# A change to a kernel

A Trainium2 kernel in raw Bass. Each change is traced through the code before it is run; then its result is given, and at the end why.

## The inputs

From the reference program:

~~~python
kernel_name = 'mk_perceiver_d2_seqx_r4_5ff850'
~~~

The reference program's inputs, by name, type and shape:

~~~text
x: float32 [64, 32, 256]
ctx_1024: float32 [64, 257, 256]
mask_BxSxS2_ik1: int32 [64, 32, 257]
L0_xattn_wq: float32 [256, 256]
L0_xattn_wk: float32 [256, 256]
L0_xattn_wv: float32 [256, 256]
L0_xattn_w_out: float32 [256, 256]
L0_attn_W1: float32 [256, 1536]
L0_attn_b1: float32 [1536]
L0_attn_W2: float32 [512, 256]
L0_attn_b2: float32 [256]
L0_attn_init_h: float32 [512]
L0_ffn_Wg: float32 [256, 8]
L0_ffn_W1: float32 [8, 256, 1024]
L0_ffn_b1: float32 [8, 1024]
L0_ffn_W2: float32 [8, 1024, 256]
L0_ffn_b2: float32 [8, 256]
L0_ffn_Ws1: float32 [256, 1024]
L0_ffn_bs1: float32 [1024]
L0_ffn_Ws2: float32 [1024, 256]
L0_ffn_bs2: float32 [256]
L1_xattn_wq: float32 [256, 256]
L1_xattn_bq: float32 [256]
L1_xattn_wk: float32 [256, 256]
L1_xattn_bk: float32 [256]
L1_xattn_wv: float32 [256, 256]
L1_xattn_bv: float32 [256]
L1_attn_Wq: float32 [256, 256]
L1_attn_bq: float32 [256]
L1_attn_Wk: float32 [256, 256]
L1_attn_bk: float32 [256]
L1_attn_Wv: float32 [256, 256]
L1_attn_bv: float32 [256]
L1_ffn_gate_w: float32 [16, 256]
L1_ffn_gate_bias: float32 [16]
L1_ffn_w1: float32 [16, 192, 256]
L1_ffn_w2: float32 [16, 256, 192]
L1_ffn_w3: float32 [16, 192, 256]
L1_ffn_ws1: float32 [192, 256]
L1_ffn_ws2: float32 [256, 192]
L1_ffn_ws3: float32 [192, 256]
~~~

## The kernel

This version passes the check below. Parts that the changes do not touch are left out, as marked.

~~~python
from contextlib import ExitStack
import numpy as np
import concourse.bass as bass
from concourse import mybir
F32 = mybir.dt.float32
BF16 = mybir.dt.bfloat16
F16 = mybir.dt.float16
I32 = mybir.dt.int32
U32 = mybir.dt.uint32
ALU = mybir.AluOpType
ACT = mybir.ActivationFunctionType
AX = mybir.AxisListType
P = 128
B, S, D = 64, 32, 256
SK = 257
T = B * S
C = D // P
G = 4
TG = T // G
NT = T // P
# ... lines 21 to 25 left out
E1, I1, K1 = 16, 192, 4
IH = I1 // 2
EPS = 1e-5
WS = 256.0
NS = 64.0
# ... lines 31 to 37 stand in the diff
    def at(self, n):
        return (n + self.credit + self.base) * self.unit
    def next(self):
        self.base += 1
        return self.at(0)
class Core:
    def __init__(self, nc, ctx, dram):
        self.nc, self.ctx, self.dram = nc, ctx, dram
        self.counts = []
    def sb(self, name, shape, dt=F32, ctx=None):
        if ctx is not None:
            name = f"{self.stage}_{name}"
        return (ctx or self.ctx).enter_context(self.nc.sbuf_tensor(name, shape, dt))
    def count(self, name, credit=0, unit=1):
        self.counts.append(Count(self.ctx.enter_context(self.nc.semaphore(name)), credit, unit))
        return self.counts[-1]
# ... lines 54 to 74 left out
def start(k):
    nc, d = k.nc, k.dram
    with nc.Block() as block:
        @block.sync
        def _(sp):
            for g in range(G):
                sp.dma_start(k.x[:, tiles_of(g), :], d["x"][g * TG:(g + 1) * TG, :].rearrange("(t p) d -> p t d", p=P)).then_inc(k.x_loaded[g].sem, 16)
        @block.scalar
        def _(act):
            act.dma_start(k.consts[:, :], d["consts"]).then_inc(k.consts_loaded.sem, 16)
        @block.gpsimd
        def _(pool):
            for s in k.counts:
                if s.credit:
                    pool.sem_inc(s.sem, s.credit * s.unit)
        @block.vector
        def _(dve):
            dve.memset(k.ones_row[:, :], 1.0)
            dve.memset(k.ones_h[:, :], 1.0)
            dve.memset(k.eps[:, :], EPS / NS ** 2)
# ... lines 95 to 101 left out
class Boundary:
    def __init__(self, weights, produce=None, project=None, take=None, fetch=None, prepare=None, rows=False, units=0):
        self.plain, self.split = weights
        self.produce, self.project, self.take = produce, project, take
        self.fetch, self.prepare, self.rows, self.units = fetch, prepare, rows, units
def boundary(k, b):
    nc, ps = k.nc, k.ps
    H = NT // 2
    PB, TB = 0, 2
    k.entered += 1
    e = k.entered
    with ExitStack() as ctx, nc.Block() as block:
# ... lines 114 to 130 left out
        def _(sp):
            for n, t in zip(b.split, raw):
                sp.dma_start(t[:, :, :], k.dram[n].rearrange("(c p) n -> p c n", p=P)).then_inc(k.split_loaded.sem, 16)
            for n in b.plain:
                sp.dma_start(k.w[n][:, :, :], k.dram[n].rearrange("(c p) n -> p c n", p=P)).then_inc(k.plain_loaded.sem, 16)
            if b.fetch:
                b.fetch(sp)
            if b.rows:
                for t in range(NT):
                    sp.wait_ge(k.l_low.sem, k.l_low.at(t + 1))
                    sp.dma_start(k.n_rows[t * P:(t + 1) * P, :], row[t % 4][:, :, :].rearrange("p x d -> p (x d)")).then_inc(k.l_rows[t % 4].sem, 16)
                for q in range(4):
                    sp.wait_ge(k.l_rows[q].sem, k.l_rows[q].at(NT // 4))
            sp.wait_ge(k.plain_loaded.sem, k.plain_loaded.at(len(b.plain)))
        @block.tensor
        def _(pe):
            def produce(s):
# ... lines 148 to 151 left out
            def turn(t):
                pe.wait_ge(k.l_low.sem, k.l_low.at(t + 1))
                pe.wait_ge(k.l_turned.sem, k.l_turned.at(t - 1))
                out = ps[:, TB + t % 2, 0:D].bitcast(F16)
                for x in range(2):
                    for c in range(C):
                        last = pe.transpose(out[:, (x * C + c) * P:(x * C + c + 1) * P], row[t % 4][:, x, c * P:(c + 1) * P], k.ident_h[:, :])
                last.then_inc(k.l_turn.sem, 1)
# ... lines 160 to 178 left out
        def _(act):
            if k.first:
                act.wait_ge(k.consts_loaded.sem, 16)
                act.activation(k.ident_h[:, :], k.c["ident"], ACT.Copy).then_inc(k.ident_ready.sem, 1)
# ... lines 183 to 186 left out
            def high(t):
# ... lines 188 to 191 left out
                act.activation(row[t % 4][:, 0, :], xn[t % 4][:, :], ACT.Copy).then_inc(k.l_high.sem, 1)
            def root(s):
                act.wait_ge(k.l_varied.sem, k.l_varied.at(s + 1))
                act.activation(sd[:, 2 * s:2 * s + 2], mean[:, 2 * s:2 * s + 2, 1], ACT.Sqrt, bias=k.eps[:, 0:1], scale=1 / NS ** 2).then_inc(k.l_std.sem, 1)
            def turned(t):
                act.wait_ge(k.l_turn.sem, k.l_turn.at(t + 1))
                act.activation(k.n[:, :, :, t * P:(t + 1) * P].rearrange("p x c n -> p (x c) n"),
                               ps[:, TB + t % 2, 0:D].bitcast(F16).rearrange("p (y n) -> p y n", n=P), ACT.Copy).then_inc(k.l_turned.sem, 1)
            def split_high(q):
                act.wait_ge(k.split_loaded.sem, k.split_loaded.at(len(b.split)))
                act.activation(pieces[q][1], pieces[q][0], ACT.Copy, scale=WS).then_inc(k.split_high.sem, 1)
# ... lines 203 to 286 left out
        last = pe.matmul(k.ps[:, 4 + u % 4, :], w[:, c, m * P:(m + 1) * P], x[:, c, group(g)], start=(n == 0), stop=(n == len(products) - 1))
    last.then_inc(k.projected.sem, 1)
def take_group(k, act, g, m, u, out, func, scale, bias=None):
# ... lines 290 to 292 left out
def after_attention(k, o_t, weight):
    def produce(pe, t, out):
# ... lines 295 to 298 left out
def stage_heads_and_recurrence(k):
    with ExitStack() as outer:
        weights = stage_weights(k, outer, ["L0_attn_W2", "L0_attn_b1", "L0_attn_b2", "L0_attn_init_h"], ["L0_attn_W1"])
        with ExitStack() as stage:
            produce = heads_attention(k, stage)
            boundary(k, Boundary(weights, produce=produce))
        recurrence(k)
def heads_attention(k, stage):
    nc, ps, c_ = k.nc, k.ps, k.c
    KR = SK - 1
    weights = stage_weights(k, stage, ["L0_xattn_wout_t"], ["L0_xattn_wq_t", "L0_xattn_wk_t", "L0_xattn_wv_t"])
    q_t = k.sb("q_t", [P, C, T], ctx=stage)
    o_t = k.sb("o_t", [P, C, T], ctx=stage)
# ... lines 312 to 328 left out
    with ExitStack() as ctx:
        ctx_t = [k.sb(f"ctx_t{p}", [P, C, SK], ctx=ctx) for p in range(2)]
# ... lines 331 to 334 left out
        k_t = [k.sb(f"k_t{p}", [P, C, SK], ctx=ctx) for p in range(2)]
        v = [k.sb(f"v{p}", [P, 2, D], ctx=ctx) for p in range(2)]
        q_blk = [k.sb(f"q_blk{p}", [P, C, 2 * S], ctx=ctx) for p in range(2)]
        neg_max = k.sb("neg_max", [P, 2, 4], ctx=ctx)
        sums = k.sb("sums", [P, 2, 4], ctx=ctx)
        inv = k.sb("inv", [P, 2, 4], ctx=ctx)
        probs = [k.sb(f"probs{p}", [P, 4, SK], ctx=ctx) for p in range(2)]
        pn = [k.sb(f"pn{p}", [P, 4, KR], ctx=ctx) for p in range(2)]
        p_t = k.sb("p_t", [P, 2, 512], ctx=ctx)
        o_half = k.sb("o_half", [P, C, S], ctx=ctx)
        KB, VB, TB, OB, SB = 0, 1, 2, 3, 4
# ... lines 346 to 349 left out
        with nc.Block() as block:
            @block.sync
            def _(sp):
                def fetch(i, p):
                    b = 2 * i + p
                    sp.wait_ge(k.a_centred.sem, k.a_centred.at(b - 1))
                    sp.dma_start(ctx_t[p][:, :, :], k.dram["ctx_t"][bass.ds(b, 1), :, :].rearrange("o (c p) n -> p (o c) n", p=P)).then_inc(k.a_ctx[p].sem, 16)
                    sp.wait_ge(k.a_maskb.sem, k.a_maskb.at(b - 1))
                    for r in range(4):
                        sp.dma_start(mask_i[p][r * S:(r + 1) * S, :], k.dram["mask"][bass.ds(b, 1), :, :].rearrange("o s n -> (o s) n")).then_inc(k.a_mask[p].sem, 16)
# ... lines 360 to 363 left out
            def _(pe):
# ... lines 365 to 386 left out
                def scores(i, p):
# ... lines 388 to 390 left out
                    for c in range(C):
                        for r in range(4):
                            rows = slice(r * S, (r + 1) * S)
# ... lines 394 to 396 left out
                    for c in range(C):
                        for r in range(4):
                            rows = slice(r * S, (r + 1) * S)
                            last = pe.matmul(ps[c * 64:(c + 1) * 64, SB + r, 0:SK], q_blk[p][rows, c, :], k_t[p][rows, c, :], start=False, stop=True)
                    last.then_inc(k.a_scored.sem, 1)
                def turn(i, p, r):
                    b = 2 * i + p
                    pe.wait_ge(k.a_normed.sem, k.a_normed.at(b + 1))
                    pe.wait_ge(k.a_ptcopied.sem, k.a_ptcopied.at(2 * b + r))
                    for j in range(4):
                        last = pe.transpose(ps[:, TB, j * P:(j + 1) * P], pn[p][:, j, r * P:(r + 1) * P], c_["ident"])
                    last.then_inc(k.a_pt.sem, 1)
                def weigh(i, p):
# ... lines 410 to 445 left out
            def _(act):
# ... lines 447 to 462 left out
                def softmax(i, p):
                    b = 2 * i + p
                    act.wait_ge(k.a_normed.sem, k.a_normed.at(b - 1))
                    for j in range(4):
                        if j % 2 == 0:
                            act.wait_ge(k.a_max.sem, k.a_max.at(2 * b + j // 2 + 1))
                        act.activation(probs[p][:, j, :], ps[:, SB + j, 0:SK], ACT.Exp, bias=neg_max[:, p, j:j + 1], accum_out=sums[:, p, j:j + 1]).then_inc(k.a_exp.sem, 1)
                def turned(i, p):
                    b = 2 * i + p
                    act.wait_ge(k.a_out.sem, k.a_out.at(b))
                    act.wait_ge(k.a_pt.sem, k.a_pt.at(2 * b + 2))
                    act.activation(p_t[:, 1, :], ps[:, TB, :], ACT.Copy).then_inc(k.a_ptcopied.sem, 1)
# ... lines 475 to 525 left out
            def _(dve):
# ... lines 527 to 537 left out
                def softmax(i, p):
                    b = 2 * i + p
                    dve.wait_ge(k.a_scored.sem, k.a_scored.at(b + 1))
                    for h in range(2):
                        dve.tensor_reduce(neg_max[:, p, 2 * h:2 * h + 2], ps[:, SB + 2 * h:SB + 2 * h + 2, 0:SK], AX.X, ALU.max, negate=True).then_inc(k.a_max.sem, 1)
                def normalise(i, p):
# ... lines 544 to 551 left out
                def turned(i, p):
                    b = 2 * i + p
                    dve.wait_ge(k.a_out.sem, k.a_out.at(b))
                    dve.wait_ge(k.a_pt.sem, k.a_pt.at(2 * b + 1))
                    dve.tensor_copy(p_t[:, 0, :], ps[:, TB, :]).then_inc(k.a_ptcopied.sem, 1)
# ... lines 557 to 588 left out
def recurrence(k):
    nc, ps = k.nc, k.ps
    N = 2
    with ExitStack() as ctx:
# ... lines 593 to 598 left out
        inv = [k.sb(f"ginv{p}", [P, TG], ctx=ctx) for p in range(N)]
# ... lines 600 to 605 left out
        with nc.Block() as block:
            @block.tensor
            def _(pe):
# ... lines 609 to 617 left out
                def outputs(g):
                    pe.wait_ge(k.r_scan.sem, k.r_scan.at(J * (g + 1)))
                    pe.wait_ge(k.r_added.sem, k.r_added.at(g))
                    for q in range(TG // P):
                        for j in range(J):
                            last = pe.matmul(out(g, q), hid[g % 2][:, j, q * P:(q + 1) * P], w2[:, j, :], start=(j == 0), stop=(j == J - 1))
                    last.then_inc(k.r_out.sem, 1)
# ... lines 625 to 693 left out
            def _(pool):
                for t in range(NT):
                    pool.tensor_tensor(k.x[:, t, :], k.x[:, t, :], bias2[:, 0, :], ALU.add).then_inc(k.r_biased.sem, 1)
def top8(k, dve, values, v8, i8, i8f):
    for t in range(NT):
        last = dve.max(v8[:, t, :], values[:, t, :])
# ... lines 700 to 702 left out
        last = dve.max_index(i8[:, t, :], v8[:, t, :], values[:, t, :])
# ... lines 704 to 707 left out
class Mixture:
    def __init__(self, n, experts, chosen, blocks, width, rows, hidden, depth, gated, shared_weight):
        self.n, self.E, self.K, self.blocks, self.width = n, experts, chosen, blocks, width
        self.rows, self.hidden, self.depth, self.gated, self.shared_weight = rows, hidden, depth, gated, shared_weight
        self.pieces = 1 if gated else 2
        self.tiles = T * chosen // P + experts - 1
        self.feeds = blocks * experts // NT
# ... lines 715 to 718 left out
FC = F0 // P
class Routing:
    def __init__(self, k, mix, ctx):
        self.w = k.sb("r_w", [P, mix.K, NT], ctx=ctx)
        self.choice = k.sb("r_choice", [P, NT, 8], ctx=ctx)
        self.slot = k.sb("r_slot", [P, NT, mix.K], I32, ctx=ctx)
        self.table = k.sb("r_table", [P, mix.tiles], ctx=ctx)
        self.expert = k.sb("r_expert", [P, mix.tiles], I32, ctx=ctx)
def route(k, mix, wg, wh, wl, scores, choose, r):
    nc, ps, c_ = k.nc, k.ps, k.c
    E, K, NTL = mix.E, mix.K, mix.tiles
    LB, PB, SB = 7, 6, 5
# ... lines 731 to 776 left out
        def _(act):
            scores(act)
        @block.sync
        def _(sp):
            first = mix.E * mix.blocks
            for q in range(mix.blocks):
                sp.wait_ge(k.t_wlow.sem, k.t_wlow.at(max(q - 1, 0)))
                sp.dma_start(raw[q % 2][:, :], k.dram[f"m{mix.n}_w"][first + q, :, :]).then_inc(k.t_raw[q % 2].sem, 16)
        @block.gpsimd
        def _(pool):
            first = mix.E * mix.blocks
            for q in range(mix.blocks):
                pool.wait_ge(k.t_raw[q % 2].sem, k.t_raw[q % 2].at(q // 2 + 1))
                pool.tensor_scalar(wh[:, first + q, :], raw[q % 2][:, :], WS, 1.0, ALU.mult, ALU.mult)
                pool.tensor_scalar(raw[q % 2][:, :], raw[q % 2][:, :], WS, 1.0, ALU.mult, ALU.mult).then_inc(k.t_cast.sem, 1)
                pool.wait_ge(k.t_cast.sem, k.t_cast.at(q + 1))
                pool.tensor_tensor(wl[:, first + q, :], raw[q % 2][:, :], wh[:, first + q, :], ALU.subtract).then_inc(k.t_wlow.sem, 1)
# ... lines 794 to 868 left out
def tiles(k, mix, wh, wl, up, activate, down, r=None):
    nc, ps = k.nc, k.ps
    shared = r is None
    N = NT if shared else mix.tiles
# ... lines 873 to 876 left out
    with ExitStack() as ctx, nc.Block() as block:
# ... lines 878 to 882 left out
        else:
            y = [k.sb(f"{name}_y{p}", [P, D], ctx=ctx) for p in range(2)]
            rows = [k.sb(f"rows{b}", [P, 2 * D], F16, ctx=ctx) for b in range(4)]
# ... lines 886 to 896 left out
        def all_tiles(eng, body, with_experts=False):
# ... lines 898 to 908 left out
        def _(pe):
            def turn(i, s, b):
                p = b % 2
                pe.wait_ge(k.t_rows[b].sem, k.t_rows[b].at(i + 1))
                pe.wait_ge(k.t_xcopied.sem, k.t_xcopied.at(s - 1))
                out = ps[:, XB + p, 0:D].bitcast(F16)
                for x in range(2 * C):
                    last = pe.transpose(out[:, x * P:(x + 1) * P], rows[b][:, x * P:(x + 1) * P], k.ident_h[:, :])
                last.then_inc(k.t_trans.sem, 1)
# ... lines 918 to 940 left out
        def _(act):
# ... lines 942 to 948 left out
            def body(i, s, b, ahead, e):
# ... lines 950 to 952 left out
                if shared:
                    for q, w, n in fed(i, s, b):
                        act.wait_ge(k.t_raw[w].sem, k.t_raw[w].at(n + 1))
                        high = wh[:, bass.ds(q, 1), :].rearrange("p o n -> p (o n)")
                        act.activation(high, raw[w][:, :], ACT.Copy, scale=WS).then_inc(k.t_cast.sem, 1)
                if not shared:
                    act.wait_ge(k.t_down.sem, k.t_down.at(s + 1))
                    act.wait_ge(k.t_stored[p].sem, k.t_stored[p].at(2 * i + b // 2))
                    act.activation(y[p][:, :], ps[:, YB + p, 0:D], ACT.Copy, scale=1 / (WS * HS)).then_inc(k.t_ycopied.sem, 1)
# ... lines 962 to 1007 left out
        def _(sp):
            def body(i, s, b, ahead, e):
                if shared:
                    for q, w, n in fed(i, s, b):
                        sp.wait_ge(k.t_wlow.sem, k.t_wlow.at(q - 1))
                        sp.dma_start(raw[w][:, :], k.dram[f"m{mix.n}_w"][bass.ds(q, 1), :, :].rearrange("o p n -> p (o n)")).then_inc(k.t_raw[w].sem, 16)
                else:
                    store(s, b % 2)
            def store(s, p):
                sp.wait_ge(k.t_ycopied.sem, k.t_ycopied.at(s + 1))
                sp.dma_start(k.y_rows[bass.ds(s * P, P), :], y[p][:, :]).then_inc(k.t_stored[p].sem, 16)
            all_tiles(sp, body)
            if not shared:
                for p in range(2):
                    sp.wait_ge(k.t_stored[p].sem, k.t_stored[p].at((N + 1 - p) // 2))
        @block.gpsimd
        def _(pool):
            def body(i, s, b, ahead, e):
                pool.wait_ge(k.t_trans.sem, k.t_trans.at(s - 3))
                pool.tensor_copy(idx[b][:, :], r.table[:, bass.ds(s, 1)]).then_inc(k.t_idx.sem, 1)
                pool.wait_ge(k.t_idx.sem, k.t_idx.at(2 * s + 1))
                pool.sem_inc(k.t_idx.sem, 1)
                pool.indirect_dma_start(rows[b][:, :], None, k.n_rows, bass.IndirectOffsetOnAxis(ap=idx[b][:, 0:1], axis=0)).then_inc(k.t_rows[b].sem, 16)
            if not shared:
                all_tiles(pool, body)
# ... lines 1033 to 1044 left out
        for p in range(2):
            k.t_raw[p].base += N * F // 2
    else:
        for s in (k.t_trans, k.t_xcopied):
            s.base += N
# ... lines 1050 to 1056 stand in the diff
    with ExitStack() as ctx, nc.Block() as block:
        y = [k.sb(f"c_y{p}", [P, K, D], ctx=ctx) for p in range(4)]
        if biases is not None:
            cw_t = k.sb("cw_t", [E + 1, T], ctx=ctx)
            hot = k.sb("cw_hot", [P, K, NT, E], ctx=ctx)
            cw = k.sb("cw", [P, NT, E + 1], ctx=ctx)
        @block.gpsimd
        def _(pool):
            for t in range(NT):
# ... lines 1066 to 1071 stand in the diff
                pe.wait_ge(k.m_cw.sem, k.m_cw.at(1))
                for t in range(NT):
                    last = pe.transpose(ps[0:E + 1, t // 4, (t % 4) * P:(t % 4 + 1) * P], cw[:, t, :], c_["ident"])
                last.then_inc(k.m_cwt.sem, 1)
                pe.wait_ge(k.g_weights.sem, k.g_weights.at(1))
                for s in range(NT // 2):
                    pe.wait_ge(k.g_based.sem, k.g_based.at(s - 3))
                    for t in (2 * s, 2 * s + 1):
                        last = pe.matmul(ps[:, CB + s % 4, t % 2 * D:(t % 2 + 1) * D], cw_t[:, t * P:(t + 1) * P], biases[:, :], start=True, stop=True)
                    last.then_inc(k.g_biased.sem, 1)
        @block.vector
        def _(dve):
            if biases is not None:
# ... lines 1085 to 1111 left out
    if biases is not None:
        for s, n in ((k.m_cw, 1), (k.m_cwt, 1), (k.g_weights, 1), (k.g_biased, NT // 2), (k.g_based, NT // 2)):
            s.base += n
    for p in range(4):
        k.g_load[p].base += K * NT // 4
def at_block(w, q, lo, n):
# ... lines 1118 to 1124 stand in the diff
        r = Routing(k, mix, stage)
        b1 = k.sb("b1", [P, (E0 + 1) * FC], ctx=stage)
        b2 = k.sb("b2", [E0 + 1, D], ctx=stage)
        weights = stage_weights(k, stage, [], ["L0_ffn_Wg"])
        boundary(k, Boundary(weights, rows=True))
        with ExitStack() as ctx:
            wh, wl = (k.sb(f"m_w{x}", [P, (E0 + 1) * mix.blocks, mix.width], F16, ctx=ctx) for x in "hl")
            route_first(k, mix, wh, wl, r, b1, b2)
# ... lines 1133 to 1139 left out
            def activate(act, e, h, bank, piece):
                for f in range(piece * FC // 2, (piece + 1) * FC // 2):
                    last = act.activation(h[:, f * P:(f + 1) * P], ps[:, bank + f // 4, (f % 4) * P:(f % 4 + 1) * P], ACT.Silu, scale=1 / (WS * NS),
                                          bias=b1[:, bass.ds(e * FC + f, 1)])
                return last
            def down(pe, e, hs, out):
                products = [(w, a, f) for w, a in three((wh, wl), hs) for f in range(FC)]
                for n, (w, a, f) in enumerate(products):
                    last = pe.matmul(out, a[:, f * P:(f + 1) * P], at_block(w, e * mix.blocks + 2 + f // 4, (f % 4) * D, D),
                                     start=(n == 0), stop=(n == len(products) - 1))
# ... lines 1150 to 1156 stand in the diff
        lg = k.sb("lg", [P, NT, E0], ctx=ctx)
        v8 = k.sb("v8", [P, NT, 8], ctx=ctx)
        i8 = k.sb("i8", [P, NT, 8], U32, ctx=ctx)
        ex = k.sb("ex", [P, NT, 8], ctx=ctx)
        z = k.sb("z", [P, 4, NT], ctx=ctx)
        def scores(act):
            act.wait_ge(k.m_shift.sem, k.m_shift.at(1))
            act.activation(ex[:, :, :], ex[:, :, :], ACT.Exp).then_inc(k.m_expd.sem, 1)
        def choose(dve):
# ... lines 1166 to 1171 left out
            dve.tensor_reduce(z[:, 0, :], ex[:, :, :], AX.X, ALU.add)
# ... lines 1173 to 1176 left out
            dve.reciprocal(z[:, 3, :], z[:, 1, :]).then_inc(k.m_chain.sem, 1)
# ... lines 1178 to 1180 left out
        with nc.Block() as block:
            @block.sync
            def _(sp):
                sp.dma_start(b1[:, :], k.dram["m0_b1"]).then_inc(k.m_bias.sem, 16)
# ... lines 1185 to 1195 stand in the diff
        def take(act, g, part):
# ... lines 1197 to 1213 stand in the diff
                project_group(k, pe, g, m, 5 * g + m, k.w["L1_xattn_wq"])
            return
        pe.wait_ge(k.p_taken.sem, k.p_taken.at(5 * g + 2))
        for m in range(C):
            u = 5 * g + 2 + m
            pe.wait_ge(k.p_taken.sem, k.p_taken.at(u - 3))
            for c in range(C):
                last = pe.matmul(ps[:, 4 + u % 4, :], k.w["L1_xattn_wk_t"][:, c, m * P:(m + 1) * P], q_t[:, c, group(g)], start=(c == 0), stop=(c == C - 1))
# ... lines 1222 to 1224 left out
        for c in range(C):
            last = pe.matmul(ps[0:1, 4 + u % 4, :], k.w["L1_xattn_bk"][:, 0, c:c + 1], q_t[:, c, group(g)], start=(c == 0), stop=(c == C - 1))
        last.then_inc(k.projected.sem, 1)
    def take(act, g, part):
        if part == 0:
            for m in range(C):
                take_group(k, act, g, m, 5 * g + m, q_t, ACT.Identity, 1 / (WS * NS), k.w["L1_xattn_bq"])
            return
        for m in range(C):
            take_group(k, act, g, m, 5 * g + 2 + m, qp_t, ACT.Copy, scale)
        u = 5 * g + 4
        act.wait_ge(k.projected.sem, k.projected.at(u + 1))
# ... lines 1237 to 1404 stand in the diff
    scale = D ** -0.5
    n = (k.n_h, k.n_l)
    bias = k.w["L1_attn_bv"]
    with ExitStack() as ctx:
        n_s = [[k.sb(f"c_n{p}{x}", [P, C, P], F16, ctx=ctx) for x in range(2)] for p in range(2)]
        q_s = [k.sb(f"c_q{p}", [P, C, P], ctx=ctx) for p in range(2)]
        v = [k.sb(f"c_v{p}", [P, D], ctx=ctx) for p in range(2)]
        neg_max = k.sb("c_neg_max", [P, 2], ctx=ctx)
        sums = k.sb("c_sums", [P, 2], ctx=ctx)
        inv = k.sb("c_inv", [P, 2], ctx=ctx)
        probs = [k.sb(f"c_probs{p}", [P, P], ctx=ctx) for p in range(2)]
        pn = [k.sb(f"c_pn{p}", [P, P], ctx=ctx) for p in range(2)]
        p_t = [k.sb(f"c_p_t{p}", [P, P], ctx=ctx) for p in range(2)]
        VB, SB, TB, OB = 0, 2, 4, 6
        wv = k.w["L1_attn_Wv_t"]
        with nc.Block() as block:
            @block.gpsimd
            def _(pool):
                with pool.Fori(0, NT // 2) as i:
                    for p in range(2):
# ... lines 1425 to 1428 left out
                        pool.tensor_copy(q_s[p][:, :, :], q_t[:, :, bass.ds(t * P, P)]).then_inc(k.c_static.sem, 1)
                        x = k.x[:, bass.ds(t, 1), :].rearrange("p o d -> p (o d)")
                        pool.tensor_tensor(x, x, bias[:, 0, :], ALU.add).then_inc(k.c_biased.sem, 1)
            @block.tensor
            def _(pe):
                def scores(i, p):
# ... lines 1435 to 1445 left out
                def weigh(i, p):
# ... lines 1447 to 1449 left out
                    pe.transpose(ps[:, TB + p, 0:P], pn[p][:, :], c_["ident"]).then_inc(k.c_trans.sem, 1)
# ... lines 1451 to 1453 left out
                    pe.matmul(ps[:, OB + p, 0:D], p_t[p][:, :], v[p][:, :], start=True, stop=True).then_inc(k.c_out.sem, 1)
# ... lines 1455 to 1465 left out
            def _(act):
                with act.Fori(0, NT // 2) as i:
                    for p in range(2):
# ... lines 1469 to 1471 left out
                        act.activation(v[p][:, :], ps[:, VB + p, 0:D], ACT.Copy, scale=1 / (WS * NS)).then_inc(k.c_vcopied.sem, 1)
                        act.wait_ge(k.c_max.sem, k.c_max.at(2 * (t + 1)))
                        act.wait_ge(k.c_normed.sem, k.c_normed.at(t - 1))
                        act.activation(probs[p][:, :], ps[:, SB + p, 0:P], ACT.Exp, scale=scale, bias=neg_max[:, p:p + 1], accum_out=sums[:, p:p + 1]).then_inc(k.c_exp.sem, 1)
            @block.vector
            def _(dve):
                with dve.Fori(0, NT // 2) as i:
                    for p in range(2):
                        t = 2 * i + p
                        dve.wait_ge(k.c_scored.sem, k.c_scored.at(t + 1))
                        dve.tensor_reduce(neg_max[:, p:p + 1], ps[:, SB + p, 0:P], AX.X, ALU.max, negate=True).then_inc(k.c_max.sem, 1)
                        dve.wait_ge(k.c_max.sem, k.c_max.at(2 * t + 1))
                        dve.tensor_scalar(neg_max[:, p:p + 1], neg_max[:, p:p + 1], scale, None, ALU.mult).then_inc(k.c_max.sem, 1)
                        dve.wait_ge(k.c_exp.sem, k.c_exp.at(t + 1))
                        dve.reciprocal(inv[:, p:p + 1], sums[:, p:p + 1]).then_inc(k.c_inv.sem, 1)
                        dve.wait_ge(k.c_inv.sem, k.c_inv.at(t + 1))
                        dve.wait_ge(k.c_trans.sem, k.c_trans.at(t - 1))
                        dve.tensor_scalar(pn[p][:, :], probs[p][:, :], inv[:, p:p + 1], None, ALU.mult).then_inc(k.c_normed.sem, 1)
                        dve.wait_ge(k.c_out.sem, k.c_out.at(t - 1))
                        dve.wait_ge(k.c_trans.sem, k.c_trans.at(t + 1))
                        dve.tensor_copy(p_t[p][:, :], ps[:, TB + p, 0:P]).then_inc(k.c_tcopied.sem, 1)
# ... lines 1493 to 1495 left out
                        dve.tensor_tensor(x, x, ps[:, OB + p, 0:D], ALU.add).then_inc(k.c_taken.sem, 1)
def stage_second_mixture(k):
    nc, ps = k.nc, k.ps
    mix = MIX1
# ... lines 1500 to 1503 left out
        boundary(k, Boundary(weights, rows=True))
# ... lines 1505 to 1526 left out
def route_second(k, mix, wh, wl, r):
    nc, ps, c_ = k.nc, k.ps, k.c
    NG, EG = 4, E1 // 4
    gate_bias = k.w["L1_ffn_gate_bias"]
    with ExitStack() as ctx:
        sc = k.sb("sc", [P, NT, E1], ctx=ctx)
        sb = k.sb("sbias", [P, NT, NG, EG], ctx=ctx)
# ... lines 1534 to 1541 left out
        def scores(act):
            act.wait_ge(k.m_logits.sem, k.m_logits.at(1))
            act.activation(sc[:, :, :].rearrange("p t e -> p (t e)"), ps[:, 7, 0:NT * E1], ACT.Sigmoid, scale=1 / (WS * NS)).then_inc(k.m_expd.sem, 1)
        def choose(dve):
# ... lines 1546 to 1569 left out
            dve.tensor_reduce(allowed[:, :, :], ranks[2], AX.X, ALU.add).then_inc(k.m_chain.sem, 1)
# ... lines 1571 to 1588 left out
            dve.tensor_reduce(z[:, 0, :], r.w[:, :, :].rearrange("p k t -> p t k"), AX.X, ALU.add).then_inc(k.m_chain.sem, 1)
# ... lines 1590 to 1592 left out
            dve.reciprocal(z[:, 1, :], z[:, 0, :]).then_inc(k.m_chain.sem, 1)
# ... lines 1594 to 1596 left out
def build(nc, dram):
    with ExitStack() as ctx:
        k = Core(nc, ctx, dram)
        k.ps = ctx.enter_context(nc.psum_tensor("ps", [P, 8, 512], F32))
# ... lines 1601 to 1604 left out
        k.c, at = {}, 0
# ... lines 1606 to 1608 left out
        k.ones_row = k.sb("ones_row", [1, SK])
# ... lines 1610 to 1693 left out
        k.t_idx = k.count("t_idx")
        k.t_cast = k.count("t_cast", 2)
        k.t_wlow = k.count("t_wlow", 2)
        k.t_gated = k.count("t_gated")
# ... lines 1698 to 1706 stand in the diff
        k.b_ocopied = k.count("b_ocopied", 2)
        k.b_oturned = k.count("b_oturned", 2)
        k.b_max = k.count("b_max")
        k.b_inv = k.count("b_inv")
# ... lines 1711 to 1721 left out
        k.consts_loaded = k.count("consts_loaded", unit=16)
        k.plain_loaded = k.count("plain_loaded", unit=16)
        k.split_loaded = k.count("split_loaded", unit=16)
        k.out_stored = k.count("out_stored", unit=16)
        k.a_last = k.count("a_last", unit=16)
        k.m_bias = k.count("m_bias", unit=16)
        k.a_ctx = [k.count(f"a_ctx{p}", unit=16) for p in range(2)]
        k.a_mask = [k.count(f"a_mask{p}", unit=16) for p in range(2)]
# ... lines 1730 to 1742 stand in the diff
            stages[s](k)
        with nc.Block() as block:
            @block.sync
            def _(sp):
                sp.dma_start(dram["out"].rearrange("(t p) d -> p t d", p=P), k.x[:, :, :]).then_inc(k.out_stored.sem, 16)
                sp.wait_ge(k.out_stored.sem, k.out_stored.at(1))
def columns(a):
    return np.ascontiguousarray(a.reshape(-1, P).T)
def lay_out(i):
    T_ = np.transpose
    a = {
        "x": i["x"].reshape(T, D), "consts": const_table(),
        "ctx_t": T_(i["ctx_1024"], (0, 2, 1)), "ctx_last_t": i["ctx_1024"][:, SK - 1, :].T, "ctx": i["ctx_1024"], "mask": i["mask_BxSxS2_ik1"],
# ... lines 1756 to 1780 left out
def kernel(**inputs):
# ... lines 1782 to 1785 left out
    dram = {n: nc.dram_tensor(f"in_{n}", a.shape, mybir.dt.from_np(a.dtype), kind="ExternalInput").ap() for n, a in arrays.items()}
    dram["out"] = nc.dram_tensor("out_0_dram", [T, D], F32, kind="ExternalOutput").ap()
# ... lines 1788 to 1790 left out
~~~

## The check

Each version is built for the chip and then run in the instruction-level simulator with its race detector on. The run must end, and the outputs must be finite and agree with the reference within bounds. A version can fail by a data race, a semaphore race, a deadlock, NaN or inf, wrong values, a read of memory that it has not written, or a refusal by the build. The simulator fills memory that was never written with NaN and refuses most reads of bytes that still belong to an earlier tile.

## Change 1, to the kernel above

~~~diff
--- before.py
+++ after.py
@@ -31,7 +31,7 @@
 HS = 16.0
 MASKED = -1e30
 TINY = 1e-37
-STAGES = range(4)
+STAGES = range(3)
 class Count:
     def __init__(self, sem, credit=0, unit=1):
         self.sem, self.credit, self.unit, self.base = sem, credit, unit, 0
@@ -1050,7 +1050,7 @@
         k.t_idx.base += 2 * N
         for b in range(4):
             k.t_rows[b].base += (N + 3 - b) // 4
-def combine(k, mix, r, biases=None):
+def combine(k, mix, r, biases=None, fetch=None):
     nc, ps, c_ = k.nc, k.ps, k.c
     E, K = mix.E, mix.K
     CB = 4
@@ -1066,6 +1066,10 @@
                 pool.wait_ge(k.g_added.sem, k.g_added.at(t - 3))
                 for n in range(K):
                     pool.indirect_dma_start(y[t % 4][:, n, :], None, k.y_rows[0:mix.tiles * P, :], bass.IndirectOffsetOnAxis(ap=r.slot[:, t, n:n + 1], axis=0)).then_inc(k.g_load[t % 4].sem, 16)
+        if fetch is not None:
+            @block.sync
+            def _(sp):
+                fetch(sp)
         if biases is not None:
             @block.tensor
             def _(pe):
@@ -1118,7 +1122,7 @@
     size = 2 * w.shape[2]
     octets = w[:, :, :].rearrange("p q n -> p (q n)").bitcast(mybir.dt.uint8)
     return octets[:, bass.ds(q * size + 2 * lo, 2 * n)].bitcast(F16)
-def stage_first_mixture(k):
+def stage_first_mixture_and_attentions(k):
     nc, ps = k.nc, k.ps
     mix = MIX0
     with ExitStack() as stage:
@@ -1150,7 +1154,7 @@
                 return last
             tiles(k, mix, wh, wl, up, activate, down)
             tiles(k, mix, wh, wl, up, activate, down, r)
-        combine(k, mix, r, b2)
+        single_and_causal_attention(k, lambda fetch: combine(k, mix, r, b2, fetch))
 def route_first(k, mix, wh, wl, r, b1, b2):
     nc, ps = k.nc, k.ps
     with ExitStack() as ctx:
@@ -1185,11 +1189,31 @@
                 sp.dma_start(b2[:, :], k.dram["m0_b2"]).then_inc(k.m_bias.sem, 16)
                 sp.wait_ge(k.m_bias.sem, 32)
         route(k, mix, k.w["L0_ffn_Wg"], wh, wl, scores, choose, r)
-def stage_single_and_causal_attention(k):
+class Ring:
+    SLOTS = 5
+    def __init__(self, k, ctx):
+        self.k = k
+        self.turned = k.sb("b_ctx_t", [P, self.SLOTS, QB, C, SK], ctx=ctx)
+        self.rows = k.sb("b_ctx", [P, self.SLOTS, QB, 2, D], ctx=ctx)
+        self.last = k.sb("b_ctx_last", [QB, self.SLOTS, D], ctx=ctx)
+    def fetch_turned(self, eng, n):
+        k, a = self.k, n % self.SLOTS
+        eng.dma_start(self.turned[:, a, :, :, :].rearrange("p j c n -> p (j c) n"), k.dram["ctx_t"][n * QB:(n + 1) * QB, :, :].rearrange("j (c p) n -> p (j c) n", p=P)).then_inc(k.b_ctx_t[a].sem, 16)
+    def fetch_rows(self, eng, n):
+        k, a = self.k, n % self.SLOTS
+        rows = k.dram["ctx"][n * QB:(n + 1) * QB, :, :]
+        for r in range(2):
+            eng.dma_start(self.rows[:, a, :, r, :], rows[:, r * P:(r + 1) * P, :].rearrange("j p d -> p j d")).then_inc(k.b_ctx[a].sem, 16)
+        eng.dma_start(self.last[:, a, :], rows[:, 2 * P:SK, :].rearrange("j o d -> j (o d)")).then_inc(k.b_ctx[a].sem, 16)
+QB = 4
+NQ = B // QB
+def single_and_causal_attention(k, combine_with):
     with ExitStack() as outer:
         weights = stage_weights(k, outer, ["L1_attn_bq", "L1_attn_bk", "L1_attn_bv"], ["L1_attn_Wq_t", "L1_attn_Wk_t", "L1_attn_Wv_t"])
-        q_t = k.sb("causal_q_t", [P, C, T], ctx=outer)
-        k_t = k.sb("causal_k_t", [P, C, T], ctx=outer)
+        qp_t = k.sb("qp_t", [P, C, T], ctx=outer)
+        ring = Ring(k, outer)
+        q_t = qp_t
+        k_t = ring.turned[:, :, :, :, :].rearrange("p a j c n -> p (a j c n)")[:, 0:C * T].rearrange("p (c t) -> p c t", c=C)
         def project(pe, g, part):
             for m in range(C):
                 project_group(k, pe, g, m, 4 * g + 2 * part + m, k.w[("L1_attn_Wq_t", "L1_attn_Wk_t")[part]])
@@ -1197,17 +1221,22 @@
             for m in range(C):
                 take_group(k, act, g, m, 4 * g + 2 * part + m, (q_t, k_t)[part], ACT.Identity, 1 / (WS * NS), k.w[("L1_attn_bq", "L1_attn_bk")[part]])
         with ExitStack() as stage:
-            produce = single_attention(k, stage)
+            produce = single_attention(k, stage, qp_t, ring, combine_with)
             boundary(k, Boundary(weights, produce=produce, project=project, take=take, units=4))
         causal_attention(k, outer, q_t, k_t)
-def single_attention(k, stage):
+def single_attention(k, stage, qp_t, ring, combine_with):
     nc, ps, c_ = k.nc, k.ps, k.c
     scale = D ** -0.5
+    A = ring.SLOTS
     q_t = k.sb("q_t", [P, C, T], ctx=stage)
     o_t = q_t
-    qp_t = k.sb("qp_t", [P, C, T], ctx=stage)
     q_bk = k.sb("q_bk", [1, T], ctx=stage)
     weights = stage_weights(k, stage, ["L1_xattn_wk_t", "L1_xattn_wv", "L1_xattn_bq", "L1_xattn_bk", "L1_xattn_bv"], ["L1_xattn_wq"])
+    def fetch_first(sp):
+        for n in range(A):
+            ring.fetch_turned(sp, n)
+            ring.fetch_rows(sp, n)
+    combine_with(fetch_first)
     def project(pe, g, part):
         if part == 0:
             for m in range(C):
@@ -1237,168 +1266,133 @@
         act.activation(q_bk[0:1, group(g)], ps[0:1, 4 + u % 4, :], ACT.Copy, scale=scale).then_inc(k.p_taken.sem, 1)
     boundary(k, Boundary(weights, project=project, take=take, units=5))
     with ExitStack() as ctx:
-        QB = 4
-        NQ = B // QB
-        ctx_t = [k.sb(f"b_ctx_t{a}", [P, QB, C, SK], ctx=ctx) for a in range(4)]
-        ctx_n = [k.sb(f"b_ctx{a}", [P, QB, 2, D], ctx=ctx) for a in range(4)]
-        ctx_l = [k.sb(f"b_ctx_last{a}", [QB, D], ctx=ctx) for a in range(4)]
-        q_s = [k.sb(f"b_q{p}", [P, C, P], ctx=ctx) for p in range(2)]
-        qb_s = [k.sb(f"b_qbk{p}", [1, P], ctx=ctx) for p in range(2)]
-        neg_max = k.sb("b_neg_max", [P, 2], ctx=ctx)
-        sums = k.sb("b_sums", [P, 2], ctx=ctx)
-        inv = k.sb("b_inv", [P, 2], ctx=ctx)
-        probs = [k.sb(f"b_probs{p}", [P, SK], ctx=ctx) for p in range(2)]
-        pn = [k.sb(f"b_pn{p}", [P, SK], ctx=ctx) for p in range(2)]
+        neg_max = k.sb("b_neg_max", [P, NQ], ctx=ctx)
+        sums = k.sb("b_sums", [P, NQ], ctx=ctx)
+        inv = k.sb("b_inv", [P, NQ], ctx=ctx)
+        probs = [k.sb(f"b_probs{p}", [P, SK], ctx=ctx) for p in range(3)]
+        pn = [k.sb(f"b_pn{p}", [P, 2 * P], ctx=ctx) for p in range(2)]
         p_t = [k.sb(f"b_p_t{p}", [P, 2, P], ctx=ctx) for p in range(2)]
         pn_l = [k.sb(f"b_pn_last{p}", [P, QB], ctx=ctx) for p in range(2)]
         p_l = [k.sb(f"b_p_last{p}", [QB, P], ctx=ctx) for p in range(2)]
         o_s = [k.sb(f"b_o{p}", [P, D], ctx=ctx) for p in range(2)]
-        SB, TB, OB, FB = 0, 2, 4, 6
+        SB, TB, OB, FB = 0, 3, 5, 7
+        def tokens(n):
+            return slice(n * P, (n + 1) * P)
         with nc.Block() as block:
             @block.sync
             def _(sp):
-                def fetch(i, a):
-                    n = 4 * i + a
-                    sp.wait_ge(k.b_scored.sem, k.b_scored.at(n - 3))
-                    sp.dma_start(ctx_t[a][:, :, :, :].rearrange("p j c n -> p (j c) n"), k.dram["ctx_t"][bass.ds(n * QB, QB), :, :].rearrange("j (c p) n -> p (j c) n", p=P)).then_inc(k.b_ctx_t[a].sem, 16)
-                with sp.Fori(0, NQ // 4) as i:
-                    for a in range(4):
-                        fetch(i, a)
+                for n in range(A, NQ):
+                    sp.wait_ge(k.b_scored.sem, k.b_scored.at(n - A + 1))
+                    ring.fetch_turned(sp, n)
+                    sp.wait_ge(k.b_out.sem, k.b_out.at(n - A + 1))
+                    ring.fetch_rows(sp, n)
             @block.gpsimd
             def _(pool):
-                def fetch(i, a):
-                    n = 4 * i + a
-                    pool.wait_ge(k.b_out.sem, k.b_out.at(n - 3))
-                    rows = k.dram["ctx"][bass.ds(n * QB, QB), :, :]
-                    for r in range(2):
-                        pool.dma_start(ctx_n[a][:, :, r, :], rows[:, r * P:(r + 1) * P, :].rearrange("j p d -> p j d")).then_inc(k.b_ctx[a].sem, 16)
-                    pool.dma_start(ctx_l[a][:, :], rows[:, 2 * P:SK, :].rearrange("j o d -> j (o d)")).then_inc(k.b_ctx[a].sem, 16)
-                with pool.Fori(0, NQ // 4) as i:
-                    for a in range(4):
-                        fetch(i, a)
                 for t in range(NT):
                     pool.tensor_tensor(k.x[:, t, :], k.x[:, t, :], k.w["L1_xattn_bv"][:, 0, :], ALU.add)
             @block.tensor
             def _(pe):
-                def scores(i, a):
-                    n, p = 4 * i + a, a % 2
-                    pe.wait_ge(k.b_ctx_t[a].sem, k.b_ctx_t[a].at(i + 1))
-                    pe.wait_ge(k.b_qs.sem, k.b_qs.at(n + 1))
-                    pe.wait_ge(k.b_exp.sem, k.b_exp.at(n - 1))
-                    pe.matmul(ps[:, SB + p, 0:SK], qb_s[p][0:1, :], k.ones_row[0:1, :], start=True, stop=False, skip_group_check=True)
-                    for j in range(QB):
-                        for c in range(C):
-                            last = pe.matmul(ps[j * S:(j + 1) * S, SB + p, 0:SK], q_s[p][:, c, j * S:(j + 1) * S], ctx_t[a][:, j, c, :],
+                def scores(n):
+                    a, out = n % A, ps[:, SB + n % 3, 0:SK]
+                    pe.wait_ge(k.b_ctx_t[a].sem, k.b_ctx_t[a].at(n // A + 1))
+                    pe.wait_ge(k.b_exp.sem, k.b_exp.at(n - 2))
+                    pe.matmul(out, q_bk[0:1, tokens(n)], k.ones_row[0:1, :], start=True, stop=False, skip_group_check=True)
+                    for c in range(C):
+                        for j in range(QB):
+                            last = pe.matmul(ps[j * S:(j + 1) * S, SB + n % 3, 0:SK], qp_t[:, c, n * P + j * S:n * P + (j + 1) * S], ring.turned[:, a, j, c, :],
                                              start=False, stop=(c == C - 1), skip_group_check=True)
                     last.then_inc(k.b_scored.sem, 1)
-                def turn(i, a):
-                    n, p = 4 * i + a, a % 2
+                def turn(n):
+                    p = n % 2
                     pe.wait_ge(k.b_normed.sem, k.b_normed.at(n + 1))
                     pe.wait_ge(k.b_tcopied.sem, k.b_tcopied.at(n - 1))
+                    pe.wait_ge(k.b_lcopied.sem, k.b_lcopied.at(n - 1))
                     for r in range(2):
                         pe.transpose(ps[:, TB + p, r * P:(r + 1) * P], pn[p][:, r * P:(r + 1) * P], c_["ident"])
                     pe.transpose(ps[0:QB, TB + p, 2 * P:3 * P], pn_l[p][:, :], c_["ident"]).then_inc(k.b_trans.sem, 1)
-                def turn_outputs(n, p):
-                    pe.wait_ge(k.b_ocopied.sem, k.b_ocopied.at(n + 1))
-                    pe.wait_ge(k.b_taken.sem, k.b_taken.at(n - 1))
-                    for c in range(C):
-                        last = pe.transpose(ps[:, FB + p, c * P:(c + 1) * P], o_s[p][:, c * P:(c + 1) * P], c_["ident"])
-                    last.then_inc(k.b_oturned.sem, 1)
-                def weigh(i, a):
-                    n, p = 4 * i + a, a % 2
-                    pe.wait_ge(k.b_ctx[a].sem, k.b_ctx[a].at(3 * (i + 1)))
+                def weigh(n):
+                    p, a = n % 2, n % A
+                    pe.wait_ge(k.b_ctx[a].sem, k.b_ctx[a].at(3 * (n // A + 1)))
                     pe.wait_ge(k.b_ocopied.sem, k.b_ocopied.at(n - 1))
                     pe.wait_ge(k.b_tcopied.sem, k.b_tcopied.at(n + 1))
-                    pe.matmul(ps[:, OB + p, 0:D], p_l[p][:, :], ctx_l[a][:, :], start=True, stop=False, skip_group_check=True)
-                    for j in range(QB):
-                        for r in range(2):
-                            last = pe.matmul(ps[j * S:(j + 1) * S, OB + p, 0:D], p_t[p][:, r, j * S:(j + 1) * S], ctx_n[a][:, j, r, :],
+                    pe.wait_ge(k.b_lcopied.sem, k.b_lcopied.at(n + 1))
+                    pe.matmul(ps[:, OB + p, 0:D], p_l[p][:, :], ring.last[:, a, :], start=True, stop=False, skip_group_check=True)
+                    for r in range(2):
+                        for j in range(QB):
+                            last = pe.matmul(ps[j * S:(j + 1) * S, OB + p, 0:D], p_t[p][:, r, j * S:(j + 1) * S], ring.rows[:, a, j, r, :],
                                              start=False, stop=(r == 1), skip_group_check=True)
                     last.then_inc(k.b_out.sem, 1)
-                scores(0, 0)
-                turn(0, 0)
-                scores(0, 1)
-                weigh(0, 0)
-                with pe.Fori(0, NQ // 4 - 1) as i:
-                    for a in range(1, 5):
-                        turn(i + a // 4, a % 4)
-                        scores(i + (a + 1) // 4, (a + 1) % 4)
-                        turn_outputs(4 * i + a - 1, (a - 1) % 2)
-                        weigh(i + a // 4, a % 4)
-                i = NQ // 4 - 1
-                for a in range(1, 4):
-                    turn(i, a)
-                    if a < 3:
-                        scores(i, a + 1)
-                    turn_outputs(4 * i + a - 1, (a - 1) % 2)
-                    weigh(i, a)
-                turn_outputs(NQ - 1, 1)
+                def turn_outputs(n):
+                    pe.wait_ge(k.b_ocopied.sem, k.b_ocopied.at(n + 1))
+                    pe.wait_ge(k.b_taken.sem, k.b_taken.at(n))
+                    for c in range(C):
+                        last = pe.transpose(ps[:, FB, c * P:(c + 1) * P], o_s[n % 2][:, c * P:(c + 1) * P], c_["ident"])
+                    last.then_inc(k.b_oturned.sem, 1)
+                scores(0)
+                scores(1)
+                for n in range(NQ + 2):
+                    if n + 2 < NQ:
+                        scores(n + 2)
+                    if n < NQ:
+                        turn(n)
+                    if 0 < n <= NQ:
+                        weigh(n - 1)
+                    if n > 1:
+                        turn_outputs(n - 2)
             @block.scalar
             def _(act):
-                def softmax(i, p):
-                    n = 2 * i + p
+                def exponential(n):
                     act.wait_ge(k.b_max.sem, k.b_max.at(n + 1))
-                    act.wait_ge(k.b_normed.sem, k.b_normed.at(n - 1))
-                    act.activation(probs[p][:, :], ps[:, SB + p, 0:SK], ACT.Exp, bias=neg_max[:, p:p + 1], accum_out=sums[:, p:p + 1]).then_inc(k.b_exp.sem, 1)
-                def outputs(n, p):
+                    act.wait_ge(k.b_normed.sem, k.b_normed.at(n - 2))
+                    act.activation(probs[n % 3][:, :], ps[:, SB + n % 3, 0:SK], ACT.Exp, bias=neg_max[:, n:n + 1], accum_out=sums[:, n:n + 1]).then_inc(k.b_exp.sem, 1)
+                def last_key(n):
+                    act.wait_ge(k.b_trans.sem, k.b_trans.at(n + 1))
+                    act.wait_ge(k.b_out.sem, k.b_out.at(n - 1))
+                    act.activation(p_l[n % 2][:, :], ps[0:QB, TB + n % 2, 2 * P:3 * P], ACT.Copy).then_inc(k.b_lcopied.sem, 1)
+                def outputs(n):
                     act.wait_ge(k.b_out.sem, k.b_out.at(n + 1))
                     act.wait_ge(k.b_oturned.sem, k.b_oturned.at(n - 1))
-                    act.activation(o_s[p][:, :], ps[:, OB + p, 0:D], ACT.Copy).then_inc(k.b_ocopied.sem, 1)
-                softmax(0, 0)
-                with act.Fori(0, NQ // 2 - 1) as i:
-                    for p in range(2):
-                        softmax(i + p, 1 - p)
-                        outputs(2 * i + p, p)
-                softmax(NQ // 2 - 1, 1)
-                outputs(NQ - 2, 0)
-                outputs(NQ - 1, 1)
+                    act.activation(o_s[n % 2][:, :], ps[:, OB + n % 2, 0:D], ACT.Copy).then_inc(k.b_ocopied.sem, 1)
+                def outputs_turned(n):
+                    act.wait_ge(k.b_oturned.sem, k.b_oturned.at(n + 1))
+                    act.activation(o_t[:, :, tokens(n)], ps[:, FB, 0:2 * P].rearrange("p (c q) -> p c q", c=C), ACT.Copy).then_inc(k.b_taken.sem, 1)
+                exponential(0)
+                exponential(1)
+                for n in range(NQ + 2):
+                    if n < NQ:
+                        last_key(n)
+                    if n > 0 and n <= NQ:
+                        outputs(n - 1)
+                    if n + 2 < NQ:
+                        exponential(n + 2)
+                    if n > 1:
+                        outputs_turned(n - 2)
             @block.vector
             def _(dve):
-                def queries(i, p):
-                    n = 2 * i + p
-                    dve.wait_ge(k.b_scored.sem, k.b_scored.at(n - 1))
-                    dve.tensor_copy(q_s[p][:, :, :], qp_t[:, :, bass.ds(n * P, P)])
-                    dve.tensor_copy(qb_s[p][0:1, :], q_bk[0:1, bass.ds(n * P, P)]).then_inc(k.b_qs.sem, 1)
-                def softmax(i, p):
-                    n = 2 * i + p
+                def maximum(n):
                     dve.wait_ge(k.b_scored.sem, k.b_scored.at(n + 1))
-                    dve.tensor_reduce(neg_max[:, p:p + 1], ps[:, SB + p, 0:SK], AX.X, ALU.max, negate=True).then_inc(k.b_max.sem, 1)
+                    dve.tensor_reduce(neg_max[:, n:n + 1], ps[:, SB + n % 3, 0:SK], AX.X, ALU.max, negate=True).then_inc(k.b_max.sem, 1)
+                def normalise(n):
+                    p = n % 2
                     dve.wait_ge(k.b_exp.sem, k.b_exp.at(n + 1))
-                    dve.reciprocal(inv[:, p:p + 1], sums[:, p:p + 1]).then_inc(k.b_inv.sem, 1)
+                    dve.reciprocal(inv[:, n:n + 1], sums[:, n:n + 1]).then_inc(k.b_inv.sem, 1)
                     dve.wait_ge(k.b_inv.sem, k.b_inv.at(n + 1))
                     dve.wait_ge(k.b_trans.sem, k.b_trans.at(n - 1))
-                    dve.tensor_scalar(pn[p][:, :], probs[p][:, :], inv[:, p:p + 1], None, ALU.mult)
-                    dve.tensor_scalar(pn_l[p][:, :], c_["sequence"], inv[:, p:p + 1], probs[p][:, 2 * P:SK], ALU.mult, ALU.mult).then_inc(k.b_normed.sem, 1)
-                def turned(i, p):
-                    n = 2 * i + p
+                    dve.tensor_scalar(pn[p][:, :], probs[n % 3][:, 0:2 * P], inv[:, n:n + 1], None, ALU.mult)
+                    dve.tensor_scalar(pn_l[p][:, :], c_["sequence"], inv[:, n:n + 1], probs[n % 3][:, 2 * P:SK], ALU.mult, ALU.mult).then_inc(k.b_normed.sem, 1)
+                def turned(n):
                     dve.wait_ge(k.b_out.sem, k.b_out.at(n - 1))
                     dve.wait_ge(k.b_trans.sem, k.b_trans.at(n + 1))
-                    dve.tensor_copy(p_l[p][:, :], ps[0:QB, TB + p, 2 * P:3 * P])
-                    dve.tensor_copy(p_t[p][:, :, :].rearrange("p r q -> p (r q)"), ps[:, TB + p, 0:2 * P]).then_inc(k.b_tcopied.sem, 1)
-                def outputs(i, p):
-                    n = 2 * i + p
-                    dve.wait_ge(k.b_oturned.sem, k.b_oturned.at(n + 1))
-                    dve.tensor_copy(o_t[:, :, bass.ds(n * P, P)], ps[:, FB + p, 0:2 * P].rearrange("p (c q) -> p c q", c=C)).then_inc(k.b_taken.sem, 1)
-                queries(0, 0)
-                queries(0, 1)
-                softmax(0, 0)
-                turned(0, 0)
-                queries(1, 0)
-                softmax(0, 1)
-                with dve.Fori(0, NQ // 2 - 2) as i:
-                    for p in range(2):
-                        turned(i + p, 1 - p)
-                        queries(i + 1 + p, 1 - p)
-                        softmax(i + 1, p)
-                        outputs(i, p)
-                for n in range(NQ - 3, NQ):
-                    turned(n // 2, n % 2)
+                    dve.tensor_copy(p_t[n % 2][:, :, :].rearrange("p r q -> p (r q)"), ps[:, TB + n % 2, 0:2 * P]).then_inc(k.b_tcopied.sem, 1)
+                maximum(0)
+                maximum(1)
+                normalise(0)
+                for n in range(NQ):
+                    if n + 1 < NQ:
+                        normalise(n + 1)
                     if n + 2 < NQ:
-                        queries((n + 2) // 2, n % 2)
-                    if n + 1 < NQ:
-                        softmax((n + 1) // 2, (n + 1) % 2)
-                    outputs((n - 1) // 2, (n - 1) % 2)
-                outputs(NQ // 2 - 1, 1)
+                        maximum(n + 2)
+                    turned(n)
     return after_attention(k, o_t, k.w["L1_xattn_wv"])
 def causal_attention(k, stage, q_t, k_t):
     nc, ps, c_ = k.nc, k.ps, k.c
@@ -1698,9 +1692,9 @@
         k.g_added = k.count("g_added", 8)
         k.b_scored = k.count("b_scored", 4)
         k.b_out = k.count("b_out", 4)
-        k.b_qs = k.count("b_qs")
-        k.b_exp = k.count("b_exp", 2)
-        k.b_normed = k.count("b_normed", 2)
+        k.b_lcopied = k.count("b_lcopied", 2)
+        k.b_exp = k.count("b_exp", 3)
+        k.b_normed = k.count("b_normed", 3)
         k.b_tcopied = k.count("b_tcopied", 2)
         k.b_trans = k.count("b_trans", 2)
         k.b_taken = k.count("b_taken", 2)
@@ -1730,13 +1724,13 @@
         k.t_raw = [k.count(f"t_raw{p}", unit=16) for p in range(2)]
         k.l_rows = [k.count(f"l_rows{p}", unit=16) for p in range(4)]
         k.g_load = [k.count(f"g_load{p}", unit=16) for p in range(4)]
-        k.b_ctx_t = [k.count(f"b_ctx_t{p}", unit=16) for p in range(4)]
-        k.b_ctx = [k.count(f"b_ctx{p}", unit=16) for p in range(4)]
+        k.b_ctx_t = [k.count(f"b_ctx_t{p}", unit=16) for p in range(Ring.SLOTS)]
+        k.b_ctx = [k.count(f"b_ctx{p}", unit=16) for p in range(Ring.SLOTS)]
         k.t_rows = [k.count(f"t_rows{p}", unit=16) for p in range(4)]
         k.t_stored = [k.count(f"t_stored{p}", 1, unit=16) for p in range(2)]
         k.x_loaded = [k.count(f"x_loaded{g}", unit=16) for g in range(G)]
         start(k)
-        stages = [stage_heads_and_recurrence, stage_first_mixture, stage_single_and_causal_attention, stage_second_mixture]
+        stages = [stage_heads_and_recurrence, stage_first_mixture_and_attentions, stage_second_mixture]
         for s in STAGES:
             k.stage = stages[s].__name__
             k.first = s == STAGES[0]
~~~

### Trace

1. The diff, in order.
- `STAGES` shrinks to 3; the stage list merges the mixture and attentions. The stage name prefix of `k.sb` changes.
- `combine` gains `fetch`, run on the sync queue inside its Block.
- `Ring` holds `turned`, `rows` and `last` in 5 slots, with semaphores `b_ctx_t[a]` and `b_ctx[a]`.
- `qp_t` moves to the outer scope and doubles as causal `q_t`; causal `k_t` becomes a view of `ring.turned`.
- The single attention is unrolled: score banks 0-2, turned probabilities 3-4, outputs 5-6, turned outputs 7. `probs` gets 3 slots.
- `last_key` and `outputs_turned` move from the vector to the scalar engine. `b_qs` goes, `b_lcopied` (credit 2) comes, `b_exp` and `b_normed` get credit 3.

2. Prefetch. Is the ring safe to write during `combine`? It is allocated in `outer` before `combine` allocates `c_y`, so both are live and disjoint. The `wh`/`wl` bytes it may reuse belong to an `ExitStack` that closes after the two `tiles` Blocks, where stores are waited with `k.t_stored[p].at(...)`. The DMAs may outlive the Block, but readers wait: `k.b_ctx_t[a].at(n // A + 1)` is 16 for n=0..4, 32 for n=5..9, 48 for n=10..14, 64 for n=15. Rows wait `at(3 * (n // A + 1))`: 48 for the first trip, matching two row DMAs and one last-row DMA. Full multiples are awaited, as the Trainium skill's DMA page requires.

3. Refill. At n=5, `b_scored.at(1)` is 5 with credit 4, so scores(0) is done; `b_out.at(1)` is 5, so weigh(0) is done. At n=15 the values are 15, so scores(10) and weigh(10) are done. The old slot's full DMA count was consumed before either, so two generations never share a partly filled semaphore.

4. Score banks. scores(n) waits `b_exp.at(n - 2)` = n+1, meaning exponentials 0..n-3 finished. scores(3) therefore follows exponential(0), which itself waited on maximum(0): both readers of bank 0 are done. `probs[n % 3]` is refilled after `b_normed.at(n - 2)` = n+1, meaning normalise(n-3) finished. The statistics now have a column per n, so they are never reused.

5. Two-slot buffers. normalise(n) waits `b_trans.at(n - 1)` = n+1, so trans(n-2) has freed `pn`. turn(n) waits both copies of n-2 before writing bank 3+n%2; weigh(n) waits both copies of n. `p_t` and `p_l` are rewritten after out(n-2). outputs(n) waits oturned(n-2), with printed credit 2. Bank 7 is single, and turn_outputs(n) waits `b_taken.at(n)` = n+2, so turned copies 0..n-1 are done. The dropped `b_qs` wait guarded only `q_s`/`qb_s`, now gone; `qp_t` and `q_bk` are complete when the preceding boundary ends.

6. Deadlock by hand. PE: s0 s1, s2 t0, s3 t1 w0, s4 t2 w1 o0, s5 t3 w2 o1. DVE: max0 max1 norm0, norm1 max2 turned0, norm2 max3 turned1, norm3 max4 turned2. ACT: e0 e1, last0 e2, last1 out0 e3, last2 out1 e4 taken0. t0 needs norm0; e2 needs max2, after norm1; norm2 needs e2 and trans0; t1 needs norm1; w0 needs turned0 and last0; out0 then runs; e3 needs max3, after norm2. s5 needs e2 and a fetch gated by scores(0). o1 needs taken0, which follows e4; e4 needs max4 and s4, both earlier. Middle trip n=8: s10 needs e7 and turned(10), queued behind rows(9), which needs out(4); done. End: n=14 has t14 w13 o12, n=15 t15 w14 o13, n=16 w15 o14, n=17 o15; ACT reaches taken15 at n=17. Nothing cycles.

7. Does the split of `turned` create a shared bank? ACT `p_l[...] , ps[0:QB, TB + n % 2, 2 * P:3 * P]` and DVE `ps[:, TB + n % 2, 0:2 * P]` both wait only for `b_trans.at(n + 1)`. No line orders them; at n=0 both read bank 3, partitions 0-3 in common. The bytes are disjoint and both are reads, so there is no data conflict, and the next write in turn(n+2) waits for both. The Trainium skill's PSUM page does say that two engines reading one bank and quadrant at once collide on silicon. Whether the check counts a read against a read is not shown. In time, ACT waits for trans(0) directly, while DVE does norm1 and max2 before turned0, which separates them on some trips without an ordering.

8. Aliases. `k_t` takes 2*2048 = 4096 elements of the ring's 5*4*2*257 = 10280. It is written by `take` in the boundary after the attention Block; slot 0's last refill (n=15) was waited by scores(15). `q_t = qp_t` is likewise overwritten only then; `o_t` is another tensor, so `produce` still reads intact outputs. `o_t = q_t` is written in the attention after the projections that read it.

9. Operands. The scalar engine reads PSUM and writes SBUF in both new copies, which is legal. Matmul loops swapped to c outer, j inner still follow one `start=True` matmul covering all four quadrants, so sums stay intact. Only the last PE instruction increments, and matmuls complete in program order.

10. Names and space. The merged prefix shows no printed clash: `c_y` against `c_q`/`c_v`, `b1` against `b_*`. The ring takes 41120 + 40960 + 5120 = 87200 bytes. With x, n, `qp_t`, `q_t` (16384 each) and `q_bk` (8192) the printed large tensors reach 160928; weights and `c_y`, `cw_t` add some tens of KiB at most. Some sizes are left out, so the exact total cannot be formed. Left-out lines of `combine` could also hold a sync body; that is not visible.

11. Weighing. All credits, slots and queue orders close. The riskiest access is the ACT/DVE pair on banks 3-4; its later overwrite is closed by `pe.wait_ge(k.b_lcopied.sem, k.b_lcopied.at(n - 1))`, while the read-read overlap itself remains open. The second risk is space. The forecast is a pass, with a bank conflict as the likeliest failure.

Verdict before the run: it passes the check (chance of passing: 63 in 100).

### Result

The version failed with a data race.

~~~text
PsumBankConflict: PSUM bank conflict (core 0): Activation READ(ps) and the earlier DVE READ(ps) both use PSUM bank 3, partitions 0-31, and nothing orders them: the earlier instruction is DVE instruction #1773 and engine Activation is only synchronized with DVE instructions through #1768.
Prior Instruction I-9226 : DVE TensorCopy wait:S[b_trans]>=3 out=[dt.float32@stage_first_mixture_and_attentions_b_p_t0_set:[[256, 128], [1, 256]]] in=[dt.float32@ps_set+1536:[[4096, 128], [1, 256]]]  update:S[b_tcopied]++1
Current Instruction I-9036 : ACT Activation wait:S[b_out]>=3 out=[dt.float32@stage_first_mixture_and_attentions_b_p_last0_set:[[128, 4], [1, 128]]] in=[dt.float32@ps_set+1792:[[4096, 4], [1, 128]], 0, 1, 0] func=ActivationFunctionType.Copy  update:S[b_lcopied]++1
Prior Instruction Traceback:
  File 
~~~

## Trying a fix

Step 7 found this pair: at n=0, ACT's `last_key` (current, `b_out` at 3) and DVE's `turned` (prior, #1773, `b_trans` at 3) share bank 3. #1768 is normalise(0), known through trans(0). ACT has to wait for turned(n); no other printed pair shares the slip.

~~~diff
--- before.py
+++ after.py
@@ -1348,4 +1348,5 @@
                 def last_key(n):
                     act.wait_ge(k.b_trans.sem, k.b_trans.at(n + 1))
+                    act.wait_ge(k.b_tcopied.sem, k.b_tcopied.at(n + 1))
                     act.wait_ge(k.b_out.sem, k.b_out.at(n - 1))
                     act.activation(p_l[n % 2][:, :], ps[0:QB, TB + n % 2, 2 * P:3 * P], ACT.Copy).then_inc(k.b_lcopied.sem, 1)
~~~

`b_tcopied.at(n + 1)` is n+3 with credit 2, so turned(n) has finished before ACT reads its bank; turn(n+2) already waits for both copies. Turned(n) follows maximum(n+2) and normalise(n+1), which need scores(n+2) and exponential(n+1). Neither needs last_key(n), so no cycle forms. DVE alone raises this semaphore, in order. What remains is a fault that this early stop hid, in the refills, the aliases or left-out lines; a pass is likelier. Chance of passing: 88 in 100.

The patched version passed the check.

The run confirms the order: the check passes with `last_key(n)` behind `turned(n)` on both banks; the patched version was not run on a chip. The patch cures the fault and keeps the split. It gives up any overlap of the two copies, and `outputs(n - 1)`, behind `last_key(n)` on ACT, now waits for `turned(n)` too. The forecast's "DVE alone raises this semaphore" is false: `start` adds the credit with `pool.sem_inc`. Its "ACT has to wait for turned(n)" is too strict: the two reads need an order, and a wait of `turned(n)` for `last_key(n)` would give one as well.

## Why change 1 failed

The rule comes from the message, and the Trainium skill's PSUM page agrees: two engines on one bank and quadrant collide, reads against reads included. Before the change, `turned` made both copies on the vector engine, one in-order queue. A chip is at risk when the reads overlap: measured overlapping ScalarE and VectorE reads raised the error, and colliding readers mostly got wrong data. Whether these two reads overlap on a chip was not measured.

The trace in hindsight. Step 7 had the pair, then wrote "The bytes are disjoint and both are reads, so there is no data conflict" and left the effect on the check open. That sentence is false: the PSUM page that it cites next says that disjoint columns do not help and that the readers mostly get wrong data. The check's list of failures does not name bank conflicts; the run reports this one as a data race. Step 7 is also wrong that both copies "wait only for `b_trans.at(n + 1)`": each also waits for `b_out.at(n - 1)`, which does not order the two copies of one n.

Step 7 then leaned on the vector engine's extra work before `turned(0)` as separation in time, which is no ordering. Step 11 left the overlap open and still forecast a pass.

Before the run, it was enough to follow who waits on `b_lcopied` and `b_tcopied` (only `turn` and `weigh`, both on TensorE) and what the waits ahead of each copy prove of the other engine. The patched version adds the wait that was missing on the scalar engine. Step 8 looks at slot 0 alone, although the 4096 elements of `k_t` also reach slot 1, which starts at element 2056. Its last refill, n=11, is waited by scores(11), so the alias holds.

To carry over. When a change moves one of two copies out of a PSUM bank to another engine, check that waits order the two reads, directly or through another engine: two reads of one bank and quadrant can collide even at disjoint columns, and a later TensorE wait on both copies does not order them.
